# A change to a kernel

A Trainium2 kernel in raw Bass. Each change is traced through the code before it is run; then its result is given, and at the end why.

## The inputs

From the reference program:

~~~python
kernel_name = 'mk_gnn_preln_d1_gnn_r8_4d08a3'
_drawn_inputs = setup_inputs
def setup_inputs(seed: int=0):
    np.random.seed(seed)
    _w = jnp.asarray
    def _rec_inputs():
        import jax
        import jax.numpy as jnp
        _gk = jax.random.key(seed)
        x = -0.000202 + 1 * jax.random.normal(jax.random.fold_in(_gk, 1), (12500, 64), jnp.float32)
        src = jax.random.randint(jax.random.fold_in(_gk, 2), (400000,), 0, 12500, jnp.int32)
        dst = jax.random.randint(jax.random.fold_in(_gk, 3), (400000,), 0, 12500, jnp.int32)
        _o = jnp.argsort(dst, stable=True)
        src = src[_o]
        dst = dst[_o]
        edge_attr_32 = -5.16925e-05 + 1.00005 * jax.random.normal(jax.random.fold_in(_gk, 12), (400000, 32), jnp.float32)
        return (x, src, dst, edge_attr_32)
    x, src, dst, edge_attr_32 = _rec_inputs()
    def _L0_gnn_setup():
        import jax, jax.numpy as jnp
        import numpy as np
        N_NODES = 12500
        N_EDGES = 400000
        EDGE_OUT = 32
        HID = 128
        NODE_OUT = 64
        N_GRAPHS = 16
        key = jax.random.key(seed)
        ks = jax.random.split(key, 9)
        x = jax.random.normal(ks[0], (N_NODES, 64), dtype=jnp.float32)
        edge_index = jax.random.randint(ks[1], (2, N_EDGES), 0, N_NODES, dtype=jnp.int64)
        edge_attr = jax.random.normal(ks[2], (N_EDGES, EDGE_OUT), dtype=jnp.float32)
        u = jax.random.normal(ks[3], (N_GRAPHS, 1), dtype=jnp.float32)
        batch = jnp.sort(jax.random.randint(ks[4], (N_NODES,), 0, N_GRAPHS, dtype=jnp.int64))
        d_in = 3 * EDGE_OUT + 1
        W1 = jax.random.normal(ks[5], (d_in, HID), dtype=jnp.float32) / np.sqrt(d_in)
        b1 = jnp.zeros((HID,), dtype=jnp.float32)
        W2 = jax.random.normal(ks[6], (HID, NODE_OUT), dtype=jnp.float32) / np.sqrt(HID)
        b2 = jnp.zeros((NODE_OUT,), dtype=jnp.float32)
        return {'x': x, 'edge_index': edge_index, 'edge_attr': edge_attr, 'u': u, 'batch': batch, 'W1': W1, 'b1': b1, 'W2': W2, 'b2': b2}
    _L0_gnn_all = _L0_gnn_setup()
    _L0_gnn_in = {k: v for k, v in _L0_gnn_all.items() if k in ('u', 'W1', 'b1', 'W2', 'b2')}
    del _L0_gnn_all
    return {'x': x, 'src': src, 'dst': dst, 'edge_attr_32': edge_attr_32, 'L0_gnn_u': _L0_gnn_in['u'], 'L0_gnn_W1': _L0_gnn_in['W1'], 'L0_gnn_b1': _L0_gnn_in['b1'], 'L0_gnn_W2': _L0_gnn_in['W2'], 'L0_gnn_b2': _L0_gnn_in['b2']}
def setup_inputs(seed=0):
    import zlib
    import numpy as np
    out = dict(_drawn_inputs(seed))
    spreads = {'L0_gnn_b1': (0.0, 0.289), 'L0_gnn_b2': (0.0, 0.1)}
    factors = {'L0_gnn_u': 3.002}
    for name, (base, spread) in spreads.items():
        noise = np.random.default_rng([zlib.crc32(name.encode()), seed]).standard_normal(out[name].shape)
        drawn = base * np.exp(spread * noise) if base else spread * noise
        out[name] = jnp.asarray(drawn.astype(out[name].dtype))
    for name, factor in factors.items():
        out[name] = (out[name] * factor).astype(out[name].dtype)
    return out
~~~

## The kernel

This version passes the check below. Parts that the changes do not touch are left out, as marked.

~~~python
from contextlib import ExitStack
import numpy as np
import concourse.bass as bass
from concourse import mybir
FP32 = mybir.dt.float32
BF16 = mybir.dt.bfloat16
I32 = mybir.dt.int32
ALU = mybir.AluOpType
ACT = mybir.ActivationFunctionType
AXIS_X = mybir.AxisListType.X
FLT_MAX = float(np.finfo(np.float32).max)
SEGMENTS = [(4, 8, 1), (13, 14, 1), (66, 39, 3), (27, 22, 2), (11, 13, 1), (4, 8, 1)]
FOLD_AT = [7, 20, 95]
BLOCKS = 98
PLANE = 128 * BLOCKS
BASE = [1 + sum(s[1] + 1 for s in SEGMENTS[:k]) for k in range(len(SEGMENTS) + 1)]
FILLS = 6
FILL_CHUNKS = 17
PLANES = BASE[1] + FILLS * FILL_CHUNKS
assert BASE[-1] <= PLANES
def build(nc, x, src, edge_attr, u, w1, b1, w2, b2, out, rows):
    P = 128
    EDGES, FEAT = edge_attr.shape
    NODES, NODE_OUT = x.shape
    HID = w1.shape[1]
    assert -(-NODES // P) == BLOCKS
    TILES = EDGES // P
    GROUP = 5
    GROUPS = 5
    CHUNK = GROUP * GROUPS
    CHUNKS = TILES // CHUNK
    assert EDGES == P * CHUNK * CHUNKS
    G_ALL = CHUNKS * GROUPS
    SLOTS = 7
    COLS = SLOTS * FEAT
    ROUNDS = BLOCKS // (2 * SLOTS)
    HALVES = 2 * ROUNDS
    assert ROUNDS * 2 * SLOTS == BLOCKS
    CAT = 3 * FEAT
    FULL_P = NODES // BLOCKS
    REST = NODES - FULL_P * BLOCKS
    BANK_COLS = 512
    RING = 16
    LAG_OUT = 2
    LAG_STORE = 5
    EARLY_END, MIDDLE_END, LATE_END = 4, 12, 18
    EARLY, MIDDLE, REMAIN = [(z - a) * FILLS for a, z in ((1, EARLY_END), (EARLY_END, MIDDLE_END), (MIDDLE_END, LATE_END))]
    SEGS = len(SEGMENTS)
    LAST = SEGS - 1
# ... lines 50 to 55 left out
    FOLDED_EARLY = len(FOLD_AT)
# ... lines 57 to 62 left out
    DEPTH = max(depth)
    RANKS = max(ranks)
    def levels(n):
        out_levels = []
        while n > 1:
            out_levels.append((n // 2, n - n // 2))
            n -= n // 2
        return out_levels
    pair_base = [ROUNDS * sum(parts[:s]) for s in range(SEGS)]
    PAIRS = ROUNDS * sum(parts)
# ... lines 73 to 75 left out
    STEPS = step_base[SEGS]
    HALF_LAST = depth[LAST] // 2
# ... lines 78 to 81 left out
    with ctx:
        def sb(name, shape, dt):
            return ctx.enter_context(nc.sbuf_tensor(name, shape, dt))
        def ps(name, shape, dt):
            return ctx.enter_context(nc.psum_tensor(name, shape, dt))
        def sem(name):
            return ctx.enter_context(nc.semaphore(name))
# ... lines 89 to 95 left out
        FILL = PLANE * FEAT // P // 2
# ... lines 97 to 103 left out
        block_2 = sb("block_2", [P, TILES, 2], BF16)
        run_sum = sb("run_sum", [P, BLOCKS, FEAT], FP32)
        run_max = sb("run_max", [P, BLOCKS, FEAT], FP32)
        x_sb = sb("x_sb", [P, BLOCKS * NODE_OUT], FP32)
        hot_block = sb("hot_block", [P, CHUNK, BLOCKS], BF16)
# ... lines 109 to 111 left out
        earlier = lent[:, 1, :, :]
# ... lines 113 to 117 left out
        ahead = sb("ahead", [P, RING, CHUNK], I32)
        edges = sb("edges", [P, GROUPS, GROUP * FEAT], FP32)
        shift = sb("shift", [BLOCKS, SEGS, P], FP32)
        shift_all = sb("shift_all", [P, 1], FP32)
# ... lines 122 to 129 left out
        divisor = sb("divisor", [P, BLOCKS], FP32)
        per_count = sb("per_count", [P, BLOCKS], FP32)
        nonempty = sb("nonempty", [P, BLOCKS], FP32)
        w1_sb = sb("w1_sb", [CAT, HID], FP32)
        w1_u = sb("w1_u", [HID, 1], FP32)
        b1_sb = sb("b1_sb", [HID, 1], FP32)
# ... lines 136 to 138 left out
        b2_sb = sb("b2_sb", [P, NODE_OUT], FP32)
        cat = sb("cat", [P, 2, SLOTS, CAT], FP32)
        cat_t = sb("cat_t", [CAT, SLOTS * P], FP32)
        hidden = sb("hidden", [HID, SLOTS * P], FP32)
        LATE = 4
# ... lines 144 to 149 left out
        place_ps = ps("place_ps", [P, 2 * BANK_COLS], FP32)
# ... lines 151 to 155 left out
        assert -(-DEPTH // 2) * SLOTS <= BANK_COLS - 2 * COLS
        last_masks = [peak_ps[:, h * 128:h * 128 + depth[LAST] * SLOTS] for h in range(2)]
        assert depth[LAST] * SLOTS <= 128
        most_ps = place_ps[0:1, 2 * P:3 * P]
        src_loaded = sem("src_loaded")
# ... lines 161 to 180 left out
        count_turned = sem("count_turned")
        left_step = sem("left_step")
        place_ready = sem("place_ready")
        picked_sum = sem("picked_sum")
        rank_clamped = sem("rank_clamped")
        position_ready = sem("position_ready")
        edges_loaded = [sem(f"edges_loaded{k}") for k in range(GROUPS)]
        edges_sent = [sem(f"edges_sent{k}") for k in range(GROUPS)]
        group_begun = sem("group_begun")
        win_loaded = [sem(f"win_loaded{h}") for h in range(2)]
        unit_step = sem("unit_step")
        win_raised = sem("win_raised")
        pairs_added = sem("pairs_added")
        unit_summed = sem("unit_summed")
        sum_folded = sem("sum_folded")
        mlp_prep = sem("mlp_prep")
        most_turned = sem("most_turned")
        turn_step = sem("turn_step")
        passes_ready = sem("passes_ready")
        x_biased = sem("x_biased")
        sums_taken = sem("sums_taken")
        half_peaked = sem("half_peaked")
        cat_ready = sem("cat_ready")
        cat_transposed = sem("cat_transposed")
        cat_copied = sem("cat_copied")
        hidden_summed = sem("hidden_summed")
        hidden_ready = sem("hidden_ready")
        out_summed = sem("out_summed")
        out_added = sem("out_added")
        out_written = [sem(f"out_written{k}") for k in range(LATE)]
        pass_over = sem("pass_over")
        pass_seen = sem("pass_seen")
        PLACE_BANK = [0, 1, 0, 1, 0]
        PLACE_USER = [1, 3, 2, 2, 2]
        LAG_TRANSPOSE, LAG_SAME, LAG_EARLIER, LAG_PLACE = 1, 2, 3, 4
        BANK_TILES = BANK_COLS // P
        SPANS = [(0, 4), (4, SLOTS)]
        cat_banks = [same_ps[0:CAT, k * BANK_COLS:(k + 1) * BANK_COLS] for k in range(2)]
        hid_banks = [hot_t_ps[:, :].bitcast(FP32), start_ps[:, :]]
        side_sums = [misc_ps[:, h * 256:h * 256 + COLS] for h in range(2)]
        last_sums = [place_ps[:, h * BANK_COLS:h * BANK_COLS + COLS] for h in range(2)]
        X_SPANS = [(0, FULL_P // 16 * 16), (FULL_P // 16 * 16, FULL_P)]
        def blocks_of_rest(f):
            return max(0, min(SLOTS, REST - f * SLOTS))
        out_sems = [[sum(16 * (len(X_SPANS) + (blocks_of_rest(e) > 0)) for e in range(f + 1) if e % LATE == k)
                     for f in range(HALVES)] for k in range(LATE)]
        OUT_SEMS = [out_sems[k][HALVES - 1] for k in range(LATE)]
        def place_slot(j):
            return place_ps[:, PLACE_BANK[j] * BANK_COLS:PLACE_BANK[j] * BANK_COLS + P]
        def has(n, lag):
            return n is None or lag <= n < G_ALL + lag
        def placed_segment(n, s):
            return s if n is None else next(k for k in range(SEGS) if n - LAG_PLACE < first[k + 1] * GROUPS)
        def opens(n):
            return n is not None and n - LAG_PLACE in [c * GROUPS for c in first[0:SEGS]]
        def lands(q, at):
            return q * (16 + 32 * (CHUNKS - 1)) + (at * 32 + 16)
        def sent(q, s):
            return q * (CHUNKS * 16 * GROUP) + first[s + 1] * 16 * GROUP
        def end_register(eng, name):
            end = eng.alloc_register(name)
            eng.reg_mov(end, 1)
            return end
        def end_pass(eng, q, end):
            eng.wait_ge(passes_ready, q + 1)
            eng.sem_inc(pass_seen, 1)
            eng.reg_load(end, passes_i[0:1, 0:1])
            eng.wait_ge(pass_over, q + 1)
            eng.sem_inc(pass_seen, 1)
        def pair_at(s, q, r, j):
            return (s, q * PAIRS + (r * parts[s] + (pair_base[s] + j)), r * 2, j * depth[s],
                    q * STEPS + (r * (parts[s] * pair_steps[s]) + (step_base[s] + j * pair_steps[s])))
        def run_chunks(eng, q, chunk, begin_fold=None):
# ... lines 254 to 284 left out
        def load_half(eng, s, f, r, h):
            plane = BASE[s] + r
            part = rows[plane * PLANE:(plane + depth[s]) * PLANE, :]
            eng.dma_start(win[:, h, 0:depth[s], :],
                          part.rearrange("(w p b) f -> p w (b f)", p=P, b=BLOCKS)[:, :, bass.ds(f * COLS, COLS)])\
                .then_inc(win_loaded[h], 16)
        def run_folds(eng, q, fold, begin_fold=None):
            for of in range(FOLDED_EARLY, LAST):
                if begin_fold is not None:
                    begin_fold(of)
                with eng.Fori(0, ROUNDS) as r:
                    for j in range(parts[of]):
                        fold(pair_at(of, q, r, j))
        block = ctx.enter_context(nc.Block())
        @block.sync
        def _(sp):
            end = end_register(sp, "sp_end")
            sp.dma_start(src_i, src_view).then_inc(src_loaded, 16)
            def fill(plane, done):
                sp.dma_start(rows[bass.ds(plane * PLANE, PLANE), :].rearrange("(p k b) f -> p k (b f)", p=P, k=2),
                             zeros[:, :].unsqueeze(1).to_broadcast([P, 2, FILL])).then_inc(done, 16)
            def load_group(c, at, k):
                sp.dma_start(edges[:, k, :], edge_view[:, bass.ds((at * CHUNK + k * GROUP) * FEAT, GROUP * FEAT)])\
                    .then_inc(edges_loaded[k], 16)
            sp.dma_start(w1_sb[:, :], w1[0:CAT, :]).then_inc(weights_loaded, 16)
            sp.dma_start(w1_u[:, :], w1[CAT, :].rearrange("(h o) -> h o", o=1)).then_inc(weights_loaded, 16)
            sp.dma_start(b1_sb[:, :], b1.rearrange("(h o) -> h o", o=1)).then_inc(weights_loaded, 16)
            sp.dma_start(u_sb[:, :], u[0:1, :].to_broadcast([HID, 1])).then_inc(weights_loaded, 16)
            sp.dma_start(w2_sb[:, :], w2[:, :]).then_inc(weights_loaded, 16)
            sp.dma_start(b2_sb[:, :], b2.rearrange("(o n) -> o n", o=1).to_broadcast([P, NODE_OUT]))\
                .then_inc(weights_loaded, 16)
            sp.wait_ge(const_made, 1)
            with sp.Fori(0, end) as q:
                def load_x():
                    sp.wait_ge(x_cleared, 1)
                    for a, z in X_SPANS:
                        sp.dma_start(x_sb[a:z, :], x[a * BLOCKS:z * BLOCKS, :].rearrange("(p b) n -> p (b n)", b=BLOCKS))\
                            .then_inc(x_loaded, 16)
                    sp.dma_start(x_sb[FULL_P:FULL_P + 1, 0:REST * NODE_OUT],
                                 x[FULL_P * BLOCKS:NODES, :].rearrange("(p b) n -> p (b n)", b=REST)).then_inc(x_loaded, 16)
                def chunk(at, done):
                    c = q * CHUNKS + at
                    for k in range(GROUPS):
                        sp.wait_ge(edges_sent[k], c * (16 * GROUP))
                        load_group(c, at, k)
                        if done is not None:
                            fill(at * FILLS + (BASE[1] - FILLS + k), done)
                            if k == GROUPS - 1:
                                fill(at * FILLS + (BASE[1] - 1), done)
                        sp.wait_ge(position_ready, c * GROUPS + (k + 1))
                        sp.dma_start(position[:, k * GROUP:(k + 1) * GROUP],
                                     ahead[:, at % RING, k * GROUP:(k + 1) * GROUP]).then_inc(edges_loaded[k], 16)
# ... lines 337 to 349 left out
                def load_last(f):
                    p = q * PAIRS + (pair_base[LAST] + f // 2)
                    sp.wait_ge(win_raised, p * 2 + (f % 2 + 1))
                    if f < 2:
                        sp.wait_ge(unit_summed, p * 2 + (f % 2 + 1))
                    load_half(sp, LAST, f, 0, f % 2)
                def store(f):
                    sp.wait_ge(out_added, q * HALVES + (f + 1))
                    k = f % LATE
                    for a, z in X_SPANS:
# ... lines 360 to 378 left out
        def _(pool):
            end = end_register(pool, "pool_end")
            nc.gpsimd.memset(zeros[:, :], 0.0).then_inc(const_made, 1)
            nc.gpsimd.memset(later_f[:, :], 0.0).then_inc(const_made, 1)
            nc.gpsimd.memset(ident_f[:, :], 0.0).then_inc(const_made, 1)
            nc.gpsimd.iota(iota_i[:, :], pattern=[[1, P]], base=0, channel_multiplier=0).then_inc(const_made, 1)
            pool.wait_ge(const_made, 4)
            nc.gpsimd.affine_select(out=later_f[:, :], in_=later_f[:, :], compare_op=ALU.is_gt, fill=-1.0,
                                    base=0, pattern=[[1, P]], channel_multiplier=-1).then_inc(const_made, 1)
            nc.gpsimd.affine_select(out=ident_f[:, :], in_=ident_f[:, :], compare_op=ALU.not_equal, fill=1.0,
                                    base=0, pattern=[[1, P]], channel_multiplier=-1).then_inc(const_made, 1)
            for s in range(SEGS):
                nc.gpsimd.memset(shift[:, s, :], float(BASE[s])).then_inc(const_made, 1)
            nc.gpsimd.memset(run_sum[:, :, :], 0.0)
            nc.gpsimd.memset(run_max[:, :, :], -FLT_MAX).then_inc(results_cleared, 1)
            with pool.Fori(0, end) as q:
                for s in range(SEGS):
                    if s == 0:
                        pool.wait_ge(first_filled, q * (ranks[0] * 16) + ranks[0] * 16)
                    if s == 1:
                        pool.wait_ge(early_filled, q * (EARLY * 16) + EARLY * 16)
                    if s == 2:
                        pool.wait_ge(middle_filled, q * (MIDDLE * 16) + MIDDLE * 16)
                    if s == 3:
                        pool.wait_ge(late_filled, q * (REMAIN * 16) + REMAIN * 16)
                    pool.sem_inc(group_begun, 1)
                    with pool.Fori(first[s], first[s + 1]) as at:
                        c = q * CHUNKS + at
                        for k in range(GROUPS):
                            pool.wait_ge(position_ready, c * GROUPS + (k + 1))
                            pool.wait_ge(edges_loaded[k], lands(q, at))
                            pool.sem_inc(group_begun, 1)
                            for j in range(GROUP):
                                t = k * GROUP + j
                                nc.gpsimd.indirect_dma_start(
                                    out=rows[:, :],
                                    out_offset=bass.IndirectOffsetOnAxis(ap=position[:, t:t + 1], axis=0),
                                    in_=edges[:, k, j * FEAT:(j + 1) * FEAT], in_offset=None)\
                                    .then_inc(edges_sent[k], 16)
                end_pass(pool, q, end)
        @block.tensor
        def _(pe):
            end = end_register(pe, "pe_end")
            pe.wait_ge(const_cast, 4)
            pe.wait_ge(const_made, 6 + SEGS)
            pe.sem_inc(unit_summed, 2)
            with pe.Fori(0, end) as q:
                def transpose_tile(m, slot, j, begin):
                    if j == 0:
                        pe.wait_ge(hot_ready, m + 1)
                        if not begin:
                            pe.wait_ge(hot_copied, m)
                    last = nc.tensor.transpose(hot_t_ps[0:BLOCKS, j * P:(j + 1) * P],
                                               hot_block[:, slot * GROUP + j, :], ident_b[:, :])
                    if j == GROUP - 1:
                        last.then_inc(hot_transposed, 1)
                def match_tile(m, slot, j, begin):
                    if j == 0:
# ... lines 437 to 440 left out
                    if j in (0, BANK_TILES):
                        a, z = ((0, BANK_TILES), (BANK_TILES, GROUP))[j // BANK_TILES]
                        nc.tensor.matmul(same_ps[:, a * P:z * P].rearrange("p (j m) -> p j m", m=P), ident_b[:, :],
                                         later_b[:, :].unsqueeze(1).to_broadcast([P, z - a, P]), start=True, stop=False,
                                         skip_group_check=True)
                    last = nc.tensor.matmul(same_ps[:, j * P:(j + 1) * P], hot, hot, start=False,
                                            stop=j in (BANK_TILES - 1, GROUP - 1), skip_group_check=True)
                    if j in (BANK_TILES - 1, GROUP - 1):
                        last.then_inc(same_ready, 1)
                def turn_counts(s):
                    pe.wait_ge(picked_sum, q * TILES + first[s + 1] * CHUNK)
                    nc.tensor.transpose(count_ps, seg_count[:, :], ident_f[0:BLOCKS, 0:BLOCKS])\
                        .then_inc(count_turned, 1)
                def open_segment(s):
                    if s > 0:
                        pe.wait_ge(count_copied, q * SEGS + s)
                    nc.tensor.matmul(start_ps[0:BLOCKS, 0:P], ident_f[0:BLOCKS, 0:BLOCKS], shift[:, s, :],
                                     start=True, stop=False, skip_group_check=True).then_inc(start_moved, 1)
                    if s > 0:
                        turn_counts(s - 1)
# ... lines 461 to 490 left out
                def sum_ranks(pair, h, a, z):
                    s, p, _, _, _ = pair
                    if a == 0:
                        pe.wait_ge(win_loaded[h], p * 16 + 16)
                        pe.wait_ge(sum_folded, p * 2 + (h + 2))
                    for r in range(a, z):
                        last = nc.tensor.matmul(side_sums[h], ident_f[:, :], win[:, h, r, :], start=(r == 0),
                                                stop=(r == depth[s] - 1))
                    if z == depth[s]:
                        last.then_inc(unit_summed, 1)
                def chunk(c, at, n, s, pair, wrapped):
                    for g in range(GROUPS):
                        step(c, at, None if n is None else n + g, g, s)
                        if pair is not None and g > 0:
                            half = depth[pair[0]] // 2
                            sum_ranks(pair, (g - 1) // 2, *((half, depth[pair[0]]), (0, half))[g % 2])
                def fold(pair):
                    for h in range(2):
                        sum_ranks(pair, h, 0, depth[pair[0]])
                run_chunks(pe, q, chunk)
                for g in range(LAG_PLACE):
                    step(q * CHUNKS + CHUNKS, CHUNKS, G_ALL + g, g, LAST)
                pe.wait_ge(count_copied, q * SEGS + SEGS)
                turn_counts(LAST)
                pe.wait_ge(left_step, q * (3 * SEGS) + 3 * SEGS)
                nc.tensor.transpose(most_ps, most_p[:, :], ident_f[:, :]).then_inc(most_turned, 1)
                run_folds(pe, q, fold)
                pe.wait_ge(mlp_prep, q * 4 + 4)
                pe.wait_ge(turn_step, q * 2 + 1)
                def sum_last(f):
                    h = f % 2
                    pe.wait_ge(pairs_added, q * HALVES + (f + 1))
                    pe.wait_ge(sum_folded, q * (PAIRS * 2) + (pair_base[LAST] * 2 + (2 if f < 2 else f + 1)))
                    if f >= 2:
                        pe.wait_ge(sums_taken, q * HALVES + (f - 1))
                    nc.tensor.matmul(last_sums[h], ident_f[:, :],
                                     run_sum[:, f * SLOTS:(f + 1) * SLOTS, :].rearrange("p b f -> p (b f)"),
                                     start=True, stop=False)
                    for r in range(HALF_LAST):
                        last = nc.tensor.matmul(last_sums[h], ident_f[:, :], paired[:, h, r, :], start=False,
                                                stop=(r == HALF_LAST - 1))
                    last.then_inc(unit_summed, 1)
                def transpose_cat(f):
                    pe.wait_ge(cat_ready, q * HALVES + (f + 1))
                    if f > 0:
                        pe.wait_ge(cat_copied, q * (2 * HALVES) + 2 * f)
                    for k, (a, z) in enumerate(SPANS):
                        for b in range(a, z):
                            last = nc.tensor.transpose(cat_banks[k][:, (b - a) * P:(b - a + 1) * P],
                                                       cat[:, f % 2, b, :], ident_f[:, :])
                        last.then_inc(cat_transposed, 1)
                def sum_hidden(f):
                    for k, (a, z) in enumerate(SPANS):
                        pe.wait_ge(cat_copied, q * (2 * HALVES) + (2 * f + k + 1))
                        if f > 0:
                            pe.wait_ge(hidden_ready, q * (2 * HALVES) + (2 * f + k - 1))
                        nc.tensor.matmul(hid_banks[k][:, 0:(z - a) * P], w1_sb[:, :], cat_t[:, a * P:z * P],
                                         start=True, stop=True).then_inc(hidden_summed, 1)
                def sum_out(f):
                    if f > 0:
                        pe.wait_ge(out_added, q * HALVES + f)
                    for k, (a, z) in enumerate(SPANS):
                        pe.wait_ge(hidden_ready, q * (2 * HALVES) + (2 * f + k + 1))
                        for b in range(a, z):
                            last = nc.tensor.matmul(misc_ps[:, b * NODE_OUT:(b + 1) * NODE_OUT],
                                                    hidden[:, b * P:(b + 1) * P], w2_sb[:, :], start=True, stop=True)
                    last.then_inc(out_summed, 1)
                for f in range(HALVES + 1):
                    if f < HALVES:
                        sum_last(f)
                    if f > 0:
                        transpose_cat(f - 1)
                        sum_hidden(f - 1)
                        sum_out(f - 1)
                end_pass(pe, q, end)
        @block.scalar
        def _(act):
            end = end_register(act, "act_end")
            act.wait_ge(split_done, 3)
            nc.scalar.activation(owner_2[:, :, :], owner.unsqueeze(2).to_broadcast([P, TILES, 2]), ACT.Copy)\
                .then_inc(owner_paired, 1)
            with act.Fori(0, end) as q:
                def copy_count(value):
                    act.wait_ge(start_moved, value)
                    nc.scalar.activation(seg_count[:, :], start_ps[0:BLOCKS, 0:P], ACT.Copy).then_inc(count_copied, 1)
                def copy_start(m, j, s, opening, begin):
                    if opening and s > 0:
                        copy_count(m * GROUP + (q * SEGS + s))
                    act.wait_ge(start_moved, m * GROUP + (q * SEGS + (s + j + 1)))
                    if not begin:
                        act.wait_ge(place_ready, m * GROUP + (j + 1 - GROUP))
                    nc.scalar.activation(start_sb[:, j, :], start_ps[0:BLOCKS, 0:P], ACT.Copy)\
                        .then_inc(start_copied, 1)
                def mark_earlier(m, slot, part):
                    a, z = ((0, BANK_TILES), (BANK_TILES, GROUP))[part]
                    act.wait_ge(same_ready, m * 2 + (part + 1))
                    nc.scalar.activation(earlier[:, slot, a * P:z * P], same_ps[:, a * P:z * P], ACT.Relu)\
                        .then_inc(earlier_ready, 1)
                def step(c, at, n, g, s):
                    group = c * GROUPS + g
                    slot = (g - LAG_TRANSPOSE) % GROUPS
                    for j in range(GROUP):
# ... lines 593 to 596 left out
                        if j == 3 and has(n, LAG_TRANSPOSE):
                            act.wait_ge(hot_transposed, group - LAG_TRANSPOSE + 1)
                            nc.scalar.activation(hot_block_t[:, slot, 0:2 * P], hot_t_ps[0:BLOCKS, 0:2 * P], ACT.Copy)
                    if has(n, LAG_TRANSPOSE):
                        nc.scalar.activation(hot_block_t[:, slot, 2 * P:], hot_t_ps[0:BLOCKS, 2 * P:GROUP * P], ACT.Copy)\
                            .then_inc(hot_copied, 1)
                def begin_fold(s):
                    for k in range(GROUPS):
                        act.wait_ge(edges_sent[k], sent(q, s))
                def load_pair(pair, h):
                    of, p, f, r, _ = pair
                    act.wait_ge(win_raised, p * 2 + (h + 1))
                    act.wait_ge(unit_summed, p * 2 + (h + 1))
                    load_half(act, of, f + h, r, h)
                def chunk(c, at, n, s, pair, wrapped):
                    for g in range(GROUPS):
                        if pair is not None and g < 2:
                            load_pair(pair, g)
                        step(c, at, None if n is None else n + g, g, s)
                def fold(pair):
                    for h in range(2):
                        load_pair(pair, h)
                run_chunks(act, q, chunk, begin_fold)
                for g in range(LAG_PLACE):
                    step(q * CHUNKS + CHUNKS, CHUNKS, G_ALL + g, g, LAST)
                copy_count(q * (TILES + SEGS) + TILES + SEGS)
                run_folds(act, q, fold, begin_fold)
                act.wait_ge(mlp_prep, q * 4 + 4)
                def concatenate(f):
                    h = f % 2
                    act.wait_ge(unit_summed, q * (PAIRS * 2) + (pair_base[LAST] * 2 + f + 3))
                    if f >= 2:
                        act.wait_ge(cat_transposed, q * (2 * HALVES) + (2 * f - 2))
                    sums = last_sums[h].rearrange("p (b f) -> p b f", f=FEAT)
                    nc.scalar.activation(run_sum[:, f * SLOTS:(f + 1) * SLOTS, :], sums, ACT.Copy)
                    nc.scalar.activation(cat[:, h, :, 0:FEAT], sums, ACT.Copy)
                    for b in range(SLOTS):
                        at = f * SLOTS + b
                        last = nc.scalar.activation(cat[:, h, b, 2 * FEAT:CAT], sums[:, b, :], ACT.Copy,
                                                    scale=per_count[:, at:at + 1])
                    last.then_inc(sums_taken, 1)
                    act.wait_ge(half_peaked, q * HALVES + (f + 1))
                    for b in range(SLOTS):
                        at = f * SLOTS + b
                        last = nc.scalar.activation(cat[:, h, b, FEAT:2 * FEAT], run_max[:, at, :], ACT.Copy,
                                                    scale=nonempty[:, at:at + 1])
                    last.then_inc(cat_ready, 1)
                def copy_cat(f):
                    for k, (a, z) in enumerate(SPANS):
                        act.wait_ge(cat_transposed, q * (2 * HALVES) + (2 * f + k + 1))
                        if f > 0:
                            act.wait_ge(hidden_summed, q * (2 * HALVES) + (2 * f + k - 1))
                        nc.scalar.activation(cat_t[:, a * P:z * P], cat_banks[k][:, 0:(z - a) * P], ACT.Copy)\
                            .then_inc(cat_copied, 1)
                def make_hidden(f):
                    if f > 0:
                        act.wait_ge(out_summed, q * HALVES + f)
                    for k, (a, z) in enumerate(SPANS):
                        act.wait_ge(hidden_summed, q * (2 * HALVES) + (2 * f + k + 1))
                        nc.scalar.activation(hidden[:, a * P:z * P], hid_banks[k][:, 0:(z - a) * P],
                                             ACT.Relu, bias=bias1[:, 0:1]).then_inc(hidden_ready, 1)
                for f in range(HALVES):
                    concatenate(f)
                    copy_cat(f)
                    make_hidden(f)
                end_pass(act, q, end)
        @block.vector
        def _(dve):
# ... lines 665 to 677 left out
            dve.wait_ge(split_done, 1)
            nc.vector.tensor_scalar(src_i, src_f[:, :], -(BLOCKS - 1) / 2, 1.0 / BLOCKS, ALU.add, ALU.mult)\
                .then_inc(split_done, 1)
            dve.wait_ge(split_done, 2)
            nc.vector.tensor_copy(owner, src_i).then_inc(split_done, 1)
            dve.wait_ge(split_done, 3)
            nc.vector.scalar_tensor_tensor(block_2[:, :, :], owner.unsqueeze(2).to_broadcast([P, TILES, 2]),
                                           -float(BLOCKS),
                                           src_f[:, :].unsqueeze(2).to_broadcast([P, TILES, 2]),
                                           ALU.mult, ALU.add).then_inc(split_done, 1)
            dve.wait_ge(const_cast, 4)
            dve.wait_ge(split_done, 4)
            dve.wait_ge(owner_paired, 1)
            with dve.Fori(0, end) as q:
                def make_hot(hot, ids, values, at, a, z):
                    pairs = values // 2
                    return nc.vector.tensor_tensor(
                        hot[:, a:z, :].rearrange("p t (v w) -> p t v w", w=2),
                        ids[:, bass.ds(at * CHUNK + a, z - a), :].unsqueeze(2).to_broadcast([P, z - a, pairs, 2]),
                        iota_b[:, 0:values].rearrange("p (v w) -> p v w", w=2).unsqueeze(1)
                        .to_broadcast([P, z - a, pairs, 2]), ALU.is_equal)
                def pick_rank(m, slot, j):
                    t = slot * GROUP + j
                    dve.wait_ge(place_ready, m * GROUP + (j + 1))
                    nc.vector.tensor_tensor_reduce(out=picked[:, j, :], in0=place_slot(j), in1=hot_owner[:, t, :],
                                                   scale=1.0, scalar=0.0, op0=ALU.mult, op1=ALU.add,
                                                   accum_out=rank_f[:, t:t + 1]).then_inc(picked_sum, 1)
                def make_positions(m, slot, c, at, s, direct, wrapped):
                    mine = slice(slot * GROUP, (slot + 1) * GROUP)
                    dve.wait_ge(picked_sum, m * GROUP + GROUP)
                    nc.vector.tensor_scalar(rank_c[:, mine], rank_f[:, mine], float(BASE[s] + ranks[s]),
                                            float(BASE[s] - 1), ALU.min, ALU.max).then_inc(rank_clamped, 1)
                    dve.wait_ge(rank_clamped, m + 1)
                    if wrapped:
                        dve.wait_ge(edges_sent[slot], c * (16 * GROUP) - (RING - 1) * 16 * GROUP)
                    place = position[:, mine] if direct else ahead[:, at % RING, mine]
                    nc.vector.scalar_tensor_tensor(place, rank_c[:, mine], float(PLANE),
                                                   src_f[:, bass.ds(at * CHUNK + slot * GROUP, GROUP)],
                                                   ALU.mult, ALU.add).then_inc(position_ready, 1)
                def take_counts(s):
                    done = q * (3 * SEGS) + 3 * s
                    dve.wait_ge(count_turned, q * SEGS + (s + 1))
                    nc.vector.tensor_scalar(left_t[:, s, :], count_ps, -float(BASE[s]), None, ALU.add).then_inc(left_step, 1)
                    dve.wait_ge(left_step, done + 1)
                    nc.vector.tensor_tensor(left_sum[:, :], left_sum[:, :], left_t[:, s, :], ALU.add)
                    nc.vector.reduce_max(most_s[:, :], left_t[:, s, :], axis=AXIS_X).then_inc(left_step, 1)
                    dve.wait_ge(left_step, done + 2)
                    nc.vector.scalar_tensor_tensor(most_p[:, :], most_s[:, :], -float(ranks[s]), most_p[:, :],
                                                   ALU.add, ALU.max).then_inc(left_step, 1)
                def step(c, at, n, g, s, wrapped):
# ... lines 728 to 740 left out
                    if has(n, LAG_PLACE):
                        make_positions(group - LAG_PLACE, (g - LAG_PLACE) % GROUPS, c - 1 if g < LAG_PLACE else c,
                                       at - 1 if g < LAG_PLACE else at, mine,
                                       n is not None and n < LAG_PLACE + GROUPS, wrapped)
                def raise_part(s, h, col, r, a, z, steps):
                    mask = beyond[:, 0:(z - a) * SLOTS].rearrange("p (r b) -> p r b", b=SLOTS)
                    nc.vector.tensor_tensor(mask,
                                            left_t[:, s, bass.ds(col, SLOTS)].unsqueeze(1).to_broadcast([P, z - a, SLOTS]),
                                            iota_f[:, r + a:r + z].unsqueeze(2).to_broadcast([P, z - a, SLOTS]),
                                            ALU.is_le).then_inc(unit_step, 1)
                    dve.wait_ge(unit_step, steps + 1)
                    return nc.vector.scalar_tensor_tensor(
                        raised[:, h, a:z, :].rearrange("p r (b f) -> p r b f", f=FEAT),
                        mask.unsqueeze(3).to_broadcast([P, z - a, SLOTS, FEAT]), -FLT_MAX,
                        win[:, h, a:z, :].rearrange("p r (b f) -> p r b f", f=FEAT), ALU.mult, ALU.add)
                def raise_half(s, h, col, r, steps):
                    half = depth[s] // 2
                    raise_part(s, h, col, r, 0, half, steps).then_inc(unit_step, 1)
                    dve.wait_ge(unit_step, steps + 2)
                    raise_part(s, h, col, r, half, depth[s], steps + 2).then_inc(win_raised, 1)
                def take_ranks(s, steps, a, z):
                    for r in range(max(a, 1), z):
                        prior = raised[:, :, 0, :] if r == 1 else peak
                        if r > 1:
                            dve.wait_ge(unit_step, steps + (r + 5))
                        nc.vector.tensor_tensor(peak, raised[:, :, r, :], prior, ALU.max).then_inc(unit_step, 1)
                def keep_peak(s, col, steps):
                    dve.wait_ge(unit_step, steps + (depth[s] + 5))
                    mine = run_max[:, bass.ds(col, 2 * SLOTS), :]
                    nc.vector.tensor_tensor(mine, mine, peak_ps[:, 0:2 * COLS].rearrange("p (b f) -> p b f", f=FEAT),
                                            ALU.max).then_inc(unit_step, 1)
                def take_max(f, steps):
                    h, col = f % 2, f * SLOTS
                    left, done = depth[LAST], 1
                    for folded, kept in levels(depth[LAST]):
                        nc.vector.tensor_tensor(raised[:, h, 0:folded, :], raised[:, h, 0:folded, :],
                                                raised[:, h, left - folded:left, :], ALU.max).then_inc(unit_step, 1)
                        done += 1
                        dve.wait_ge(unit_step, steps + done)
                        left = kept
                    mine = run_max[:, col:col + SLOTS, :]
                    nc.vector.tensor_tensor(mine, mine, raised[:, h, 0, :].rearrange("p (b f) -> p b f", f=FEAT), ALU.max)\
                        .then_inc(half_peaked, 1)
                    dve.sem_inc(sum_folded, 1)
                def fold_sum(p, h, col, sums):
                    dve.wait_ge(unit_summed, p * 2 + (h + 3))
                    mine = run_sum[:, bass.ds(col, SLOTS), :]
                    return nc.vector.tensor_tensor(mine, mine, sums.rearrange("p (b f) -> p b f", f=FEAT), ALU.add)
                def raise_pair(pair, h):
                    of, p, f, r, steps = pair
                    dve.wait_ge(win_loaded[h], p * 16 + 16)
                    if h == 1:
                        dve.wait_ge(win_raised, p * 2 + 3)
                    raise_half(of, h, f * SLOTS + h * SLOTS, r, steps + 3 * h)
                def max_ranks(pair, a, z):
                    of, p, f, _, steps = pair
                    if a == 0:
                        dve.wait_ge(win_raised, p * 2 + 4)
                    take_ranks(of, steps, a, z)
                    if z == depth[of]:
                        keep_peak(of, f * SLOTS, steps)
                def add_sums(pair, h):
                    _, p, f, _, _ = pair
                    fold_sum(p, h, f * SLOTS + h * SLOTS, side_sums[h]).then_inc(sum_folded, 1)
                def chunk(c, at, n, s, pair, wrapped):
                    for g in range(GROUPS):
# ... lines 807 to 819 left out
                def fold(pair):
                    for h in range(2):
                        raise_pair(pair, h)
                    add_sums(pair, 0)
                    max_ranks(pair, 0, depth[pair[0]])
                    add_sums(pair, 1)
# ... lines 826 to 829 left out
                for g in range(LAG_PLACE):
                    step(q * CHUNKS + CHUNKS, CHUNKS, G_ALL + g, g, LAST, True)
                take_counts(LAST)
                prep = q * 4
                dve.wait_ge(weights_loaded, 6 * 16)
                nc.vector.tensor_scalar(left_sum[:, :], left_sum[:, :], shift_all[:, 0:1], None, ALU.add)\
                    .then_inc(mlp_prep, 1)
                nc.vector.scalar_tensor_tensor(bias1[:, :], w1_u[:, :], u_sb[:, 0:1], b1_sb[:, :], ALU.mult, ALU.add)
                dve.wait_ge(mlp_prep, prep + 1)
                nc.vector.tensor_scalar(divisor[:, :], left_sum[:, :], 1.0, None, ALU.max).then_inc(mlp_prep, 1)
                nc.vector.tensor_scalar(nonempty[:, :], left_sum[:, :], 0.0, None, ALU.is_gt).then_inc(mlp_prep, 1)
                dve.wait_ge(mlp_prep, prep + 3)
                nc.vector.reciprocal(per_count[:, :], divisor[:, :]).then_inc(mlp_prep, 1)
                dve.wait_ge(most_turned, q + 1)
                nc.vector.reduce_max(most[:, :], most_ps, axis=AXIS_X).then_inc(turn_step, 1)
# ... lines 845 to 854 left out
                nc.vector.tensor_tensor(x_sb[:, :].rearrange("p (b n) -> p b n", n=NODE_OUT),
                                        x_sb[:, :].rearrange("p (b n) -> p b n", n=NODE_OUT),
                                        b2_sb[:, :].unsqueeze(1).to_broadcast([P, BLOCKS, NODE_OUT]), ALU.add)\
                    .then_inc(x_biased, 1)
                dve.wait_ge(x_biased, q + 1)
                def add_out(f):
                    dve.wait_ge(out_summed, q * HALVES + (f + 1))
                    k = f % LATE
                    if f >= LATE:
                        dve.wait_ge(out_written[k], q * OUT_SEMS[k] + out_sems[k][f - LATE])
                    cols = slice(f * SLOTS * NODE_OUT, (f + 1) * SLOTS * NODE_OUT)
                    nc.vector.tensor_tensor(late[:, k, :], x_sb[:, cols], misc_ps[:, 0:SLOTS * NODE_OUT], ALU.add)\
                        .then_inc(out_added, 1)
                def raise_last(f):
                    h = f % 2
                    p = q * PAIRS + (pair_base[LAST] + f // 2)
                    dve.wait_ge(win_loaded[h], p * 16 + 16)
                    if f >= 2:
                        dve.wait_ge(unit_summed, p * 2 + (h + 1))
                    nc.vector.tensor_tensor(paired[:, h, :, :], win[:, h, 0:HALF_LAST, :],
                                            win[:, h, HALF_LAST:2 * HALF_LAST, :], ALU.add).then_inc(pairs_added, 1)
                    mask = last_masks[h].rearrange("p (r b) -> p r b", b=SLOTS)
                    nc.vector.tensor_tensor(mask, left_t[:, LAST, f * SLOTS:(f + 1) * SLOTS].unsqueeze(1)
                                            .to_broadcast([P, depth[LAST], SLOTS]),
                                            iota_f[:, 0:depth[LAST]].unsqueeze(2).to_broadcast([P, depth[LAST], SLOTS]),
                                            ALU.is_le).then_inc(unit_step, 1)
                    dve.wait_ge(unit_step, q * STEPS + (step_base[LAST] + f * last_steps) + 1)
                    nc.vector.scalar_tensor_tensor(
                        raised[:, h, 0:depth[LAST], :].rearrange("p r (b f) -> p r b f", f=FEAT),
                        mask.unsqueeze(3).to_broadcast([P, depth[LAST], SLOTS, FEAT]), -FLT_MAX,
                        win[:, h, 0:depth[LAST], :].rearrange("p r (b f) -> p r b f", f=FEAT), ALU.mult, ALU.add)\
                        .then_inc(win_raised, 1)
                for f in range(HALVES + LAG_OUT):
                    if f < HALVES:
                        raise_last(f)
                    if f >= LAG_OUT:
                        add_out(f - LAG_OUT)
                    if f < HALVES:
                        dve.wait_ge(win_raised, q * (PAIRS * 2) + (pair_base[LAST] * 2 + f + 3))
                        take_max(f, q * STEPS + (step_base[LAST] + f * last_steps))
                for k in range(LATE):
                    dve.wait_ge(out_written[k], q * OUT_SEMS[k] + OUT_SEMS[k])
                dve.wait_ge(passes_ready, q + 1)
                dve.sem_inc(pass_seen, 1)
                dve.reg_load(end, passes_i[0:1, 0:1])
                dve.sem_inc(pass_over, 1)
def kernel(x, src, dst, edge_attr_32, L0_gnn_u, L0_gnn_W1, L0_gnn_b1, L0_gnn_W2, L0_gnn_b2):
    import concourse.bacc as bacc
    from concourse.bass_utils import run_bass_kernel_spmd
    nc = bacc.Bacc("TRN2", target_bir_lowering=False, num_devices=1)
    given = {"x": x, "src": src, "edge_attr": edge_attr_32, "u": L0_gnn_u, "w1": L0_gnn_W1, "b1": L0_gnn_b1,
             "w2": L0_gnn_W2, "b2": L0_gnn_b2}
    arrays, aps = {}, {}
    for name, value in given.items():
        a = np.ascontiguousarray(value)
        arrays[f"in_{name}"] = a
        aps[name] = nc.dram_tensor(f"in_{name}", a.shape, mybir.dt.from_np(a.dtype), kind="ExternalInput").ap()
    edges, feat = aps["edge_attr"].shape
    out = nc.dram_tensor("out", aps["x"].shape, FP32, kind="ExternalOutput").ap()
    rows = nc.dram_tensor("sorted_rows", (PLANES * PLANE, feat), FP32, kind="Internal").ap()
    build(nc, aps["x"], aps["src"], aps["edge_attr"], aps["u"], aps["w1"], aps["b1"], aps["w2"], aps["b2"], out, rows)
    r = run_bass_kernel_spmd(nc, [arrays], core_ids=[0])
    return r.results[0]["out"]
~~~

## The check

Each version is built for the chip and then run in the instruction-level simulator with its race detector on. The run must end, and the outputs must be finite and agree with the reference within bounds. A version can fail by a data race, a semaphore race, a deadlock, NaN or inf, wrong values, a read of memory that it has not written, or a refusal by the build. The simulator fills memory that was never written with NaN and refuses most reads of bytes that still belong to an earlier tile.

## Change 1, to the kernel above

~~~diff
--- before.py
+++ after.py
@@ -199,8 +199,9 @@
         passes_ready = sem("passes_ready")
         x_biased = sem("x_biased")
         sums_taken = sem("sums_taken")
+        means_taken = sem("means_taken")
+        peaks_taken = sem("peaks_taken")
         half_peaked = sem("half_peaked")
-        cat_ready = sem("cat_ready")
         cat_transposed = sem("cat_transposed")
         cat_copied = sem("cat_copied")
         hidden_summed = sem("hidden_summed")
@@ -523,6 +524,7 @@
                     pe.wait_ge(sum_folded, q * (PAIRS * 2) + (pair_base[LAST] * 2 + (2 if f < 2 else f + 1)))
                     if f >= 2:
                         pe.wait_ge(sums_taken, q * HALVES + (f - 1))
+                        pe.wait_ge(means_taken, q * HALVES + (f - 1))
                     nc.tensor.matmul(last_sums[h], ident_f[:, :],
                                      run_sum[:, f * SLOTS:(f + 1) * SLOTS, :].rearrange("p b f -> p (b f)"),
                                      start=True, stop=False)
@@ -531,7 +533,9 @@
                                                 stop=(r == HALF_LAST - 1))
                     last.then_inc(unit_summed, 1)
                 def transpose_cat(f):
-                    pe.wait_ge(cat_ready, q * HALVES + (f + 1))
+                    pe.wait_ge(sums_taken, q * HALVES + (f + 1))
+                    pe.wait_ge(means_taken, q * HALVES + (f + 1))
+                    pe.wait_ge(peaks_taken, q * HALVES + (f + 1))
                     if f > 0:
                         pe.wait_ge(cat_copied, q * (2 * HALVES) + 2 * f)
                     for k, (a, z) in enumerate(SPANS):
@@ -555,13 +559,13 @@
                             last = nc.tensor.matmul(misc_ps[:, b * NODE_OUT:(b + 1) * NODE_OUT],
                                                     hidden[:, b * P:(b + 1) * P], w2_sb[:, :], start=True, stop=True)
                     last.then_inc(out_summed, 1)
-                for f in range(HALVES + 1):
-                    if f < HALVES:
-                        sum_last(f)
-                    if f > 0:
-                        transpose_cat(f - 1)
-                        sum_hidden(f - 1)
-                        sum_out(f - 1)
+                sum_last(0)
+                for f in range(HALVES):
+                    transpose_cat(f)
+                    sum_hidden(f)
+                    if f + 1 < HALVES:
+                        sum_last(f + 1)
+                    sum_out(f)
                 end_pass(pe, q, end)
         @block.scalar
         def _(act):
@@ -629,18 +633,7 @@
                         act.wait_ge(cat_transposed, q * (2 * HALVES) + (2 * f - 2))
                     sums = last_sums[h].rearrange("p (b f) -> p b f", f=FEAT)
                     nc.scalar.activation(run_sum[:, f * SLOTS:(f + 1) * SLOTS, :], sums, ACT.Copy)
-                    nc.scalar.activation(cat[:, h, :, 0:FEAT], sums, ACT.Copy)
-                    for b in range(SLOTS):
-                        at = f * SLOTS + b
-                        last = nc.scalar.activation(cat[:, h, b, 2 * FEAT:CAT], sums[:, b, :], ACT.Copy,
-                                                    scale=per_count[:, at:at + 1])
-                    last.then_inc(sums_taken, 1)
-                    act.wait_ge(half_peaked, q * HALVES + (f + 1))
-                    for b in range(SLOTS):
-                        at = f * SLOTS + b
-                        last = nc.scalar.activation(cat[:, h, b, FEAT:2 * FEAT], run_max[:, at, :], ACT.Copy,
-                                                    scale=nonempty[:, at:at + 1])
-                    last.then_inc(cat_ready, 1)
+                    nc.scalar.activation(cat[:, h, :, 0:FEAT], sums, ACT.Copy).then_inc(sums_taken, 1)
                 def copy_cat(f):
                     for k, (a, z) in enumerate(SPANS):
                         act.wait_ge(cat_transposed, q * (2 * HALVES) + (2 * f + k + 1))
@@ -782,6 +775,20 @@
                     nc.vector.tensor_tensor(mine, mine, raised[:, h, 0, :].rearrange("p (b f) -> p b f", f=FEAT), ALU.max)\
                         .then_inc(half_peaked, 1)
                     dve.sem_inc(sum_folded, 1)
+                def scaled(values, factors, f):
+                    return values, factors[:, f * SLOTS:(f + 1) * SLOTS].unsqueeze(2).to_broadcast([P, SLOTS, FEAT])
+                def concatenate(f):
+                    h, col = f % 2, f * SLOTS
+                    dve.wait_ge(unit_summed, q * (PAIRS * 2) + (pair_base[LAST] * 2 + f + 3))
+                    if f >= 2:
+                        dve.wait_ge(cat_transposed, q * (2 * HALVES) + (2 * f - 2))
+                    nc.vector.tensor_tensor(cat[:, h, :, 2 * FEAT:CAT],
+                                            *scaled(last_sums[h].rearrange("p (b f) -> p b f", f=FEAT), per_count, f),
+                                            ALU.mult).then_inc(means_taken, 1)
+                    dve.wait_ge(half_peaked, q * HALVES + (f + 1))
+                    nc.vector.tensor_tensor(cat[:, h, :, FEAT:2 * FEAT],
+                                            *scaled(run_max[:, col:col + SLOTS, :], nonempty, f),
+                                            ALU.mult).then_inc(peaks_taken, 1)
                 def fold_sum(p, h, col, sums):
                     dve.wait_ge(unit_summed, p * 2 + (h + 3))
                     mine = run_sum[:, bass.ds(col, SLOTS), :]
@@ -892,6 +899,7 @@
                     if f < HALVES:
                         dve.wait_ge(win_raised, q * (PAIRS * 2) + (pair_base[LAST] * 2 + f + 3))
                         take_max(f, q * STEPS + (step_base[LAST] + f * last_steps))
+                        concatenate(f)
                 for k in range(LATE):
                     dve.wait_ge(out_written[k], q * OUT_SEMS[k] + OUT_SEMS[k])
                 dve.wait_ge(passes_ready, q + 1)
~~~

### Trace

1. The diff by hunk.
   - Semaphores: `means_taken` and `peaks_taken` are added and `cat_ready` goes, for a net growth of one.
   - `sum_last`, for f >= 2, gains a wait on `means_taken` (`place_ps` banks 0 and 1).
   - `transpose_cat` waits on `sums_taken`, `means_taken` and `peaks_taken` at f+1.
   - The tensor loop becomes `sum_last(0)`, then per f: transpose, hidden, `sum_last(f + 1)`, out.
   - ScalarE `concatenate` keeps two copies (`run_sum`, `cat[..., 0:FEAT]`). It loses 14 scaled copies and the `half_peaked` wait.
   - VectorE gains `concatenate`: two `tensor_tensor` multiplies of shape [128, 7, 32] into `cat[..., 64:96]` and `cat[..., 32:64]`, called after `take_max`.

2. Constants. BLOCKS is 98 and SLOTS is 7, so ROUNDS is 7 and HALVES is 14. COLS is 224 fp32, or 896 bytes, inside the 2 KiB bank of `last_sums[h]`. Banks alternate with f % 2, as do the two slots of `cat`.

3. Is each new operand legal? The means multiply reads one PSUM tensor and `per_count` from SBUF with a zero step, so only one input is PSUM. The peaks multiply reads `run_max` and `nonempty`, both SBUF, and writes SBUF. Every operand starts at partition 0, so the different-quadrant hazard does not arise. Shapes agree: [P, 7, 32] on all three operands. The slice `per_count[:, 7f:7f+7]` picks the same factors as the removed `per_count[:, at:at + 1]`, at = 7f+b.

4. Who orders `per_count` before VectorE reads it? Its reciprocal makes the fourth `mlp_prep` increment, and the printed VectorE lines wait only to `prep + 3`. The Trainium skill's VectorE page warns that the DRAIN does not make a same-engine read-after-write safe. Here VectorE first waits on `unit_summed` for half f. TensorE makes that increment after `pe.wait_ge(mlp_prep, q * 4 + 4)`. The chain reciprocal, `mlp_prep` 4, matmul, `unit_summed`, multiply closes it. `nonempty` is increment 3, already waited on.

5. `run_max`: `take_max(f)` writes slots 7f to 7f+6 with `half_peaked`; the multiply waits for `q * HALVES + (f + 1)`. That is 1 at f=0, 7 at f=6, 14 at f=13. The read-after-write is closed by a semaphore. ScalarE no longer reads `run_max`, so losing its wait exposes nothing there.

6. First trips of the new order, with B = `pair_base[LAST]*2`, q = 0. `sum_last(0)` needs `pairs_added` 1 and brings `unit_summed` to B+3. ScalarE copies and makes `sums_taken` 1. VectorE finishes `take_max(0)`, waits B+3, and makes `means_taken` 1 and `peaks_taken` 1. `transpose_cat(0)` passes, ScalarE `copy_cat(0)` feeds `sum_hidden(0)`, and `make_hidden(0)` has no `out_summed` wait. `sum_last(1)` needs `pairs_added` 2, which VectorE makes in `raise_last(1)` without needing half 0's output. `sum_out(0)` then follows.

7. Does moving `sum_out` behind `sum_last` close a circle? At VectorE iteration 2, `raise_last(2)` waits B+3, already there, and `add_out(0)` waits `out_summed` 1. TensorE reaches `sum_out(0)` after `sum_last(1)`, whose `pairs_added` 2 came at VectorE iteration 1. In general `add_out(f-2)` needs `sum_out(f-2)`, which lies behind `sum_last(f-1)`, and that needs `raise_last(f-1)` from the iteration before. No circle. VectorE `concatenate(f)` needs `sum_last(f)`, which lies behind `sum_hidden(f-1)`. That needs `copy_cat(f-1)`, and its `hidden_ready` values reach only 2f-2, from `make_hidden(f-2)`. `make_hidden(f-2)` needs `out_summed` f-2, which `sum_out(f-3)` supplies. All come earlier on TensorE.

8. A middle trip, f=6. `sum_last(6)` waits `sum_folded` B+7: base B+2 plus five `take_max` calls, halves 0 to 4. VectorE made those before iteration 6. `sums_taken` 5 and `means_taken` 5 cover half 4, the last reader of bank 0. `sum_out(5)` waits `out_added` 5, meaning `add_out(4)`, which VectorE performs at iteration 6 before `concatenate(6)` and after `raise_last(6)`. `add_out(4)` needs `sum_out(4)`, which is behind `sum_last(5)`. This resolves.

9. The last trip. At f=13 the `if f + 1 < HALVES` skips the sum, and `sum_out(13)` waits `out_added` 13. VectorE supplies it as `add_out(12)` at iteration 14, after `concatenate(13)`; iteration 15 takes the last output. Total `unit_summed` increments remain 14 per pass. The SP loop around `load_last` and `store` is partly left out; the visible waits there are unchanged.

10. `cat` slot reuse: at f=2 both writers wait `cat_transposed` 2, both spans of half 0. At f=13 the value is 24, halves 0 to 11. The columns 0:32 by ScalarE and 32:96 by VectorE are disjoint bytes, interleaved by block. `transpose_cat` waits for all three producers, so every one of the 96 columns is written before its read. Between passes, the final output waits and `pass_over` order these.

11. ScalarE's unsignalled `run_sum` copy: `sums_taken` now sits on the following copy. The Trainium skill calls ScalarE's queue strict FIFO, and the increment fires when the later instruction completes. Does TensorE overwrite the bank too soon? At f >= 2 `sums_taken` and `means_taken` both guard it, so neither reader is passed by the next write.

12. Can ScalarE and VectorE read one bank together? Both wait for the same B+f+3 and read `last_sums[h]`. Nothing orders these two reads. The Trainium skill's PSUM page says read against read on one bank and quadrant collides on silicon. In the usual timing ScalarE starts on the sum while VectorE is still raising and reducing, but no semaphore fixes that. Both accesses are reads of identical unchanging data, so neither data value depends on the order; whether the check counts the bank overlap is not settled by any printed line.

13. Space and leftovers: no buffer is added. No printed line still names `cat_ready`; left-out lines cannot be judged. The arithmetic stays fp32 multiplication by the same factors, and empty blocks still give a finite `-FLT_MAX * 0`.

14. Weighing. Deadlock, stale factors and early overwrite all close on counted waits. The riskiest new access is VectorE's read of `last_sums[h]`: against TensorE it is closed by `pe.wait_ge(means_taken, q * HALVES + (f - 1))`. Against ScalarE's read only its being read-only protects it. The forecast is a pass, with a bank conflict as the leading alternative.

Verdict before the run: it passes the check (chance of passing: 70 in 100).

### Result

The version failed with a data race.

~~~text
PsumBankConflict: PSUM bank conflict (core 0): DVE READ(place_ps) and the earlier Activation READ(place_ps) both use PSUM bank 4, partitions 0-31, and nothing orders them: the earlier instruction is Activation instruction #5746 and engine DVE is only synchronized with Activation instructions through #5702.
Prior Instruction I-19268 : ACT Activation out=[dt.float32@cat_set:[[1344, 128], [96, 7], [1, 32]]] in=[dt.float32@place_ps_set:[[1024, 128], [1, 224]], 0, 1, 0] func=ActivationFunctionType.Copy  update:S[sums_taken]++1
Current Instruction I-27071 : DVE TensorTensor wait:S[unit_summed]>=R[DVE_tmp_27053] out=[dt.float32@cat_set+64:[[1344, 128], [96, 7], [1, 32]]] in=[dt.float32@place_ps_set:[[1024, 128], [1, 224]], dt.float32@per_count_set:[[98, 128], [1, 7], [0, 32]]] op=AluOpType.mult  update:S[means_taken]++1
~~~

## Trying a fix

Step 12 found this: ScalarE's `sums_taken` copy (#5746) and VectorE's `means_taken` multiply both read `last_sums[h]`, here bank 4, after the same `unit_summed` count. VectorE is synchronized only through #5702. It must wait for `sums_taken` f+1, after ScalarE's last read.

~~~diff
--- before.py
+++ after.py
@@ -783,4 +783,5 @@
                     if f >= 2:
                         dve.wait_ge(cat_transposed, q * (2 * HALVES) + (2 * f - 2))
+                    dve.wait_ge(sums_taken, q * HALVES + (f + 1))
                     nc.vector.tensor_tensor(cat[:, h, :, 2 * FEAT:CAT],
                                             *scaled(last_sums[h].rearrange("p (b f) -> p b f", f=FEAT), per_count, f),
~~~

The count f+1 includes half f's second ScalarE copy, so both bank reads precede the multiply. ScalarE's next read of that bank follows `sum_last(f + 2)`, which waits for `means_taken`. No circle forms: ScalarE reaches `concatenate(f)` through `make_hidden(f - 1)`, whose `out_summed` needs only `add_out(f - 3)`, from VectorE iteration f-1. No buffer or semaphore is added. A second fault hidden behind the first, perhaps in left-out lines, remains the main risk. Chance of passing: 92 in 100.

The patched version passed the check.

The run confirms that the added wait removes the reported conflict and brings no deadlock; the patched version was not run on a chip. It cures the fault, giving up overlap between ScalarE's copies and VectorE's means multiply. "It must wait" is too strong: ScalarE could instead wait for `means_taken`. "Needs only `add_out(f - 3)`" is false: `sum_out(f - 2)` also waits for `hidden_ready`, and it stands behind `sum_last(f - 1)`, which needs `raise_last(f - 1)`. These come earlier on ScalarE and VectorE, so there is still no circle.

## Why change 1 failed

The PSUM page of the Trainium skill decides the case: two engines may not touch one bank and 32-partition quadrant at once, reads against reads included. In the passing kernel ScalarE made all these reads itself, on its in-order queue.

A run on a chip could go wrong: the page measures ScalarE-read with VectorE-read there as `PSUM_COLLISION`, mostly with wrong data, when the accesses overlap. Whether these two would overlap there is not run.

The trace in hindsight. Step 12 found the exact pair, wrote "Nothing orders these two reads", cited the page that says such reads collide, and then set it aside: "Both accesses are reads of identical unchanging data, so neither data value depends on the order". That conclusion is false for reads that collide, and it assumed a conflict needs a write. Two engines on one bank and quadrant at once collide, whatever the bytes. Its remark that no printed line settles whether the check counts the overlap is fair, since the check section does not name bank conflicts. The page's rule and the two equal `unit_summed` waits, both in view, were still reason enough to forecast a failure.

Step 14 repeated the error in "only its being read-only protects it". Being read-only protects nothing here.

The wait values that decide steps 8 to 10 hold on a recount: `sum_folded` base plus 7 at f=6, `cat_transposed` 24 at f=13, and `out_added` 13 before `sum_out(13)`. Step 9's "Total `unit_summed` increments remain 14 per pass" is false as written: 14 is the share of `sum_last`, while `sum_ranks` increments it too and the waits advance by `PAIRS * 2` per pass. The slip does not touch the fault. The trace named no second fault, and the patched version showed none.

To carry over. When a change moves one of several accesses to a PSUM bank and quadrant to another engine, check that semaphores, directly or through a chain, order the two engines' accesses. A shared wait on the TensorE producer orders each after the matmul, but not against the other, and read against read still conflicts.
